# A change to a kernel

A Trainium2 kernel in raw Bass. Each change is traced through the code before it is run; then its result is given, and at the end why.

## The inputs

From the reference program:

~~~python
kernel_name = 'mk_xattn_ffn_d4_seqx_r8_21d7cd'
~~~

The reference program's inputs, by name, type and shape:

~~~text
x: float32 [4, 256, 256]
ctx_2048: float32 [4, 256, 256]
L0_ffn_router_weight: float32 [16, 256]
L0_ffn_router_bias: float32 [16]
L0_ffn_gate_up_proj: float32 [16, 256, 512]
L0_ffn_gate_up_proj_bias: float32 [16, 512]
L0_ffn_down_proj: float32 [16, 256, 256]
L0_ffn_down_proj_bias: float32 [16, 256]
L1_ffn_gate_w: float32 [704, 256]
L1_ffn_up_w: float32 [704, 256]
L1_ffn_down_w: float32 [256, 704]
L1_ffn_gate_s: float32 [704]
L1_ffn_up_s: float32 [704]
L1_ffn_down_s: float32 [256]
L2_xattn_Wi: float32 [768, 16]
L2_xattn_bi: float32 [16]
L2_xattn_Wf: float32 [768, 16]
L2_xattn_bf: float32 [16]
L2_xattn_ln_scale: float32 [256]
L2_ffn_weight: float32 [256, 256]
L2_ffn_bias: float32 [256]
L3_xattn_ln_w: float32 [256]
L3_xattn_ln_b: float32 [256]
L3_xattn_wq: float32 [2048, 256]
L3_xattn_wq_scale: float32 []
L3_xattn_q_in_scale: float32 [256]
L3_xattn_wqx: float32 [2048, 256]
L3_xattn_wqx_scale: float32 []
L3_xattn_qx_in_scale: float32 [256]
L3_xattn_wk: float32 [1024, 256]
L3_xattn_wk_scale: float32 []
L3_xattn_k_in_scale: float32 [256]
L3_xattn_wv: float32 [1024, 256]
L3_xattn_wv_scale: float32 []
L3_xattn_v_in_scale: float32 [256]
L3_xattn_w_kv_x: float32 [2048, 256]
L3_xattn_qln_w: float32 [128]
L3_xattn_qln_b: float32 [128]
L3_xattn_kln_w: float32 [128]
L3_xattn_kln_b: float32 [128]
L3_xattn_qxln_w: float32 [128]
L3_xattn_qxln_b: float32 [128]
L3_xattn_kxln_w: float32 [128]
L3_xattn_kxln_b: float32 [128]
L3_xattn_wproj: float32 [256, 4096]
L3_xattn_proj_w_scale: float32 []
L3_xattn_proj_in_scale: float32 []
L3_xattn_proj_smooth: float32 [4096]
L3_ffn_Wr: float32 [256, 1]
L3_ffn_br: float32 [1]
L3_ffn_W1: float32 [256, 1024]
L3_ffn_b1: float32 [1024]
L3_ffn_W2: float32 [1024, 256]
L3_ffn_b2: float32 [256]
~~~

## The kernel

This version passes the check below. Parts that the changes do not touch are left out, as marked.

~~~python
from contextlib import ExitStack
import concourse.bass as bass
from concourse import mybir
F32 = mybir.dt.float32
F32R = mybir.dt.float32r
BF16 = mybir.dt.bfloat16
U16 = mybir.dt.uint16
I32 = mybir.dt.int32
ALU = mybir.AluOpType
ACT = mybir.ActivationFunctionType
AX = mybir.AxisListType
RMAX = bass.bass_isa.ReduceOp.max
RADD = bass.bass_isa.ReduceOp.add
P = 128
B, S, D = 4, 256, 256
T = B * S // P
KD = D // P
NE, TOPK = 16, 4
INTER = 704
NI = 6
NH, DH = 16, 16
# ... lines 22 to 27 left out
FP8_MAX = 448.0
FP8_MAGIC = 1572864.0
FP8_TINY = 2.0 ** -6
# ... lines 31 to 37 stand in the diff
    _at += _w
NCOL = _at
ROWS = {}
_at = 0
for _n, _w in [("rb", 16), ("ds", D), ("lns", D), ("b2f", D), ("b2", D), ("s_q", 1), ("s_qx", 1), ("s_k", 1),
               ("s_v", 1), ("s_pw", 1), ("s_pi", 1), ("br", 1)]:
# ... lines 44 to 51 stand in the diff
        self.eng, self.sem, self.n = eng, sem, 0
    def do(self, ins):
        ins.then_inc(self.sem, 1)
        self.n += 1
        return self.n
    def sync(self):
        if self.n:
            self.eng.wait_ge(self.sem, self.n)
def build(nc, x_d, ctx_d, ctxT_d, cst_d, cols_d, rows_d, rw_d, guw_d, dw_d, bd_d, gwT_d, uwT_d, dwT_d,
          wif_d, w2T_d, wg_d, wkx_d, wvx_d, wp_d, W1_d, W2_d, out_d):
    ctx_mgr = ExitStack()
    with ctx_mgr:
        def sb(name, shape, dt=F32):
            return ctx_mgr.enter_context(nc.sbuf_tensor(name, shape, dt))
        def sem(name):
            return ctx_mgr.enter_context(nc.semaphore(name))
        x = sb("x", [P, T, D])
        y = sb("y", [P, T, D])
        yT = sb("yT", [P, KD, T * P])
        cx = sb("cx", [P, T, D])
        cxT = sb("cxT", [P, KD, T * P])
        cst = sb("cst", [P, NCST])
        cols = sb("cols", [P, NCOL])
        rows = sb("rows", [P, NROW])
        identb = sb("identb", [P, P], BF16)
        causal = sb("causal", [P, P], BF16)
# ... lines 78 to 81 left out
        with nc.sbuf_tensor("arena", [P, ARENA], F32) as arena:
            pass
        with ExitStack() as second:
            def gr(name, shape):
                return second.enter_context(nc.sbuf_tensor(name, shape, F32R))
# ... lines 87 to 93 left out
        with ExitStack() as third:
            def br(name, shape):
                return third.enter_context(nc.sbuf_tensor(name, shape, F32R))
# ... lines 97 to 100 left out
            third.enter_context(nc.sbuf_tensor("b_space", [P, 19200 - 8192], F32))
# ... lines 102 to 105 left out
        psum = [ctx_mgr.enter_context(nc.psum_tensor(f"bank{i}", [P, 512], F32)) for i in range(8)]
        ident = cst[:, 0:128]
        def col(name, i=0, p=P):
            return cols[0:p, COLS[name][0] + i:COLS[name][0] + i + 1]
        def row(name, p=P):
            return rows[0:p, ROWS[name][0]:ROWS[name][1]]
        class Region:
            def __init__(self, at, end):
                self.at, self.end = at, end
            def take(self, shape, dt=F32):
                n = 1
                for s_ in shape:
                    n *= s_
                words = n if dt == F32 else (n + 1) // 2
                ap = arena[:, self.at:self.at + words]
                self.at += words
                assert self.at <= self.end, (self.at, self.end)
                if dt != F32:
                    ap = ap.bitcast(dt)
                if len(shape) > 1:
                    names = "abcde"[:len(shape)]
                    ap = ap.rearrange("p (%s) -> p %s" % (" ".join(names), " ".join(names)),
                                      **{n_: s_ for n_, s_ in zip(names, shape)})
                return ap
# ... lines 130 to 133 left out
        s_stage = sem("stage_done")
        s_stat, s_rs, s_y = sem("ln_stats"), sem("ln_rstd"), sem("ln_out")
        s_cb = sem("bf16_consts")
        uses, count = {}, [0] * 8
        def plan(key, bank):
            assert key not in uses, key
            uses[key] = (bank, count[bank])
            count[bank] += 1
        def claim(pe, key):
            b_, n = uses[key]
            if n:
                pe.wait_ge(emptied[b_], n)
            return psum[b_]
        def fill(ins, key):
            ins.then_inc(filled[uses[key][0]], 1)
        def take(eng, key):
            b_, n = uses[key]
            eng.wait_ge(filled[b_], n + 1)
            return psum[b_]
        def empty(ins, key):
            ins.then_inc(emptied[uses[key][0]], 1)
        def have(eng, key):
            b_, n = uses[key]
            eng.wait_ge(emptied[b_], n + 1)
        LN = {"n": 0, "dve": 0, "pool": 0}
        def ln_dve(dve, V, k, src, eps):
# ... lines 160 to 166 left out
            for t in range(T):
                dve.tensor_scalar(y[:, t, :], src[:, t, :], mv[:, t, 0:1], rs[:, t:t + 1],
                                  ALU.subtract, ALU.mult).then_inc(s_y, 1)
        def ln_pool(pool, C, k, eps, twice=False):
# ... lines 171 to 216 left out
        def setup_dve(dve, V):
            dve.wait_ge(s_cst, 48)
            V.do(dve.tensor_copy(identb[:, :], ident))
            dve.tensor_copy(causal[:, :], cst[:, 128:256]).then_inc(s_cb, 1)
# ... lines 221 to 362 left out
        def K_tr_act(act, n):
# ... lines 364 to 366 left out
            empty(act.activation(K_chunk(n), o[:, :].rearrange("p (h d) -> p h d", d=P), ACT.Identity,
                                 scale=g_kc[:, 2:3], bias=g_kc[:, 3:4]), ("K", "t", n))
# ... lines 369 to 382 left out
        b_z = sb("b_z", [P, 256])
# ... lines 384 to 388 left out
        def split_y_act(act, half):
            have(act, ("B", "yt", 2 * half))
            have(act, ("B", "yt", 2 * half + 1))
            hs = slice(half * 512, half * 512 + 512)
            act.copy(b_yh[:, :, hs], yT[:, :, hs]).then_inc(s_byh, 1)
        def split_y_dve(dve, half):
            dve.wait_ge(s_byh, half + 1)
            hs = slice(half * 512, half * 512 + 512)
            dve.tensor_tensor(b_yl[:, :, hs], yT[:, :, hs], b_yh[:, :, hs].bitcast(F32), ALU.subtract)\
                .then_inc(s_byl, 1)
        def split_e_act(act, e):
# ... lines 400 to 402 left out
            act.copy(b_wh[e % 2][:, :, :], b_w[e % NWB]).then_inc(s_bwh, 1)
# ... lines 404 to 410 left out
        def split_d_act(act, e):
# ... lines 412 to 414 left out
            act.copy(b_dh[e % 2][:, :, :], b_d[e % NWB]).then_inc(s_bdh, 1)
# ... lines 416 to 458 left out
        def B_pe(pe):
# ... lines 460 to 486 left out
            for i in range(NIT + 2):
                if i < NIT:
# ... lines 489 to 494 left out
                    for d in range(2):
                        for gu in range(2):
# ... lines 497 to 499 left out
                            hs = slice(half * 512, half * 512 + 512)
# ... lines 501 to 525 left out
        def B_act(act):
# ... lines 527 to 533 left out
            act.activation(b_s[:, :, :], b_lg[:, :, :], ACT.Exp).then_inc(s_bex, 1)
            for n in range(11, NK):
                K_raw_act(act, n)
            for i in range(NIT):
# ... lines 538 to 545 left out
                for d in range(2):
# ... lines 547 to 549 left out
                    act.copy(b_hh[i % 3][:, d, :], b_u[:, w, d, :]).then_inc(s_bhh, 1)
                if 2 <= i < NK + 2:
                    K_tr_act(act, i - 2)
        def B_pool(pool, C):
# ... lines 554 to 556 left out
            for i in range(NIT):
# ... lines 558 to 566 left out
                for d in range(2):
# ... lines 568 to 570 left out
                    pool.tensor_tensor(b_hl[i % 3][:, d, :], b_u[:, w, d, :], b_hh[i % 3][:, d, :].bitcast(F32),
                                       ALU.subtract).then_inc(s_bhl, 1)
        def B_dve(dve, V):
# ... lines 574 to 599 left out
            dve.tensor_tensor(lgf, lgf, b_m8[:, :, 0:1].to_broadcast([P, T, NE]), ALU.subtract).then_inc(s_blg, 1)
# ... lines 601 to 613 left out
                m = dve.tensor_scalar(b_g[:, w, d, :], o[:, :], col("bgu", e * 4 + d), 7.0, ALU.add, ALU.min)
# ... lines 615 to 650 left out
                        empty(dve.tensor_copy(b_sT[0:NE, c * 512:c * 512 + 512], o[0:NE, :]), ("B", "sT", c))
# ... lines 652 to 661 left out
                        empty(dve.tensor_tensor(xb, xb, o[:, :], ALU.add), ("B", "bd", c))
# ... lines 663 to 684 left out
        def C_pe(pe):
            pe.wait_ge(s_cb, 1)
            pe.wait_ge(s_cq, 1)
            for c in range(4):
                o = claim(pe, ("C", "qT", c))
                ob = o[:, :].bitcast(BF16)
                for k in range(KD):
                    for h in range(2):
                        m = pe.transpose(ob[:, k * 256 + h * P:k * 256 + h * P + P], c_q[:, 2 * c + h, k, :],
                                         identb[:, :])
                fill(m, ("C", "qT", c))
            for t in range(T):
                o = claim(pe, ("C", "o", t))
                have(pe, ("C", "qT", t // 2))
                for k in range(KD):
                    m = pe.matmul(o[:, k * 256:k * 256 + 256], c_qT[:, k, t * P:t * P + P],
# ... lines 701 to 706 stand in the diff
                               o[:, :].bitcast(BF16)[:, 0:512].rearrange("p (k n) -> p k n", k=KD)), ("C", "qT", c))
        def C_dve(dve, V):
            yb = y[:, :, :].rearrange("p t (k n) -> p (t k) n", k=2)
# ... lines 710 to 717 left out
            V.do(dve.tensor_tensor(c_v.rearrange("p t k n -> p (t k) n"), yb,
                                   c_rx[:, :, :].rearrange(flat).unsqueeze(2).to_broadcast([P, 16, P]), ALU.mult))
# ... lines 720 to 728 left out
            for t in range(T):
# ... lines 730 to 737 left out
                            V.do(m)
                    if k == 0:
                        V.sync()
# ... lines 741 to 750 stand in the diff
        d_o = d_reg.take([2, 512])
        s_dw, s_dsg = sem("d_loaded"), sem("d_sig")
        for b in range(B):
            plan(("D", "yt", b), b)
        di = 4
        for half in range(2):
            for it in range(NI):
                for gu in range(2):
                    plan(("D", "gu", half, it, gu), di % 8)
                    di += 1
            for c in range(2):
                plan(("D", "dn", half, c), di % 8)
                di += 1
        rows_of = [P] * (NI - 1) + [INTER - P * (NI - 1)]
        def D_sp(sp):
            sp.wait_ge(s_stage, 2)
# ... lines 767 to 770 left out
            sp.dma_start(d_dw[0:rows_of[-1], NI - 1, :], dwT_d[(NI - 1) * P:INTER, :]).then_inc(s_dw, 16)
        def D_pe(pe):
            yt_pe(pe, K_D, "D")
            pe.wait_ge(s_dw, 64)
            for half in range(2):
# ... lines 776 to 786 left out
                for c in range(2):
                    key = ("D", "dn", half, c)
                    o = claim(pe, key)
                    pe.wait_ge(emptied[uses[("D", "gu", half, NI - 1, 1)][0]],
# ... lines 791 to 808 left out
        def D_dve(dve, V):
            for half in range(2):
                for it in range(NI):
# ... lines 812 to 815 left out
                    empty(dve.scalar_tensor_tensor(out=d_t[0:r, n % 2, :], in0=o[0:r, :], scalar=col("gs", it, r),
                                                   in1=d_sg[0:r, n % 2, :], op0=ALU.mult, op1=ALU.mult),
                          ("D", "gu", half, it, 0))
                    have(dve, ("D", "gu", half, it, 0))
                    o = take(dve, ("D", "gu", half, it, 1))
                    if half == 1 and it == 0:
                        bk, m_ = uses[("D", "dn", 0, 1)]
                        dve.wait_ge(filled[bk], m_ + 1)
                    empty(dve.scalar_tensor_tensor(out=d_h[0:r, it, :], in0=o[0:r, :], scalar=col("us", it, r),
                                                   in1=d_t[0:r, n % 2, :], op0=ALU.mult, op1=ALU.mult),
                          ("D", "gu", half, it, 1))
                for c in range(2):
                    key = ("D", "dn", half, c)
                    o = take(dve, key)
                    empty(dve.tensor_tensor(d_o[:, c, :].rearrange("p (q d) -> p q d", q=2),
                                            o[:, :].rearrange("p (q d) -> p q d", q=2),
                                            row("ds").unsqueeze(1).to_broadcast([P, 2, D]), ALU.mult), key)
                    have(dve, key)
# ... lines 834 to 859 stand in the diff
        s_e1, s_e2, s_emp, s_eM, s_em = (sem("e_absf"), sem("e_log1p"), sem("e_negM_parts"), sem("e_a_and_m"),
# ... lines 861 to 879 stand in the diff
                    plan(("E", "ld", 4 * s_ + i), ld_bank)
                    ld_bank ^= 1
                for i in range(4):
                    plan(("E", "qk", 4 * s_ + i), 2 + i)
            if s_ >= 6 and s_ % 4 == 2:
                for q in range(2):
                    plan(("E", "hv", s_ // 4 - 1, q), ld_bank)
                    ld_bank ^= 1
            if 1 <= s_ <= NQ and (s_ - 1) % 2 == 0:
                plan(("E", "hT", (s_ - 1) // 2), 6 + (s_ - 1) // 2 % 2)
        def E_sp(sp):
            sp.wait_ge(s_stage, 2)
# ... lines 892 to 953 stand in the diff
                    have(pe, ("E", "hT", 2 * b + 1))
                    for q in range(2):
                        o = claim(pe, ("E", "hv", b, q))
                        for gr in range(4):
                            m = pe.transpose(o[:, gr * P:gr * P + P], e_hT[:, gr, q * P:q * P + P], ident)
                        fill(m, ("E", "hv", b, q))
                if 1 <= s_ <= NQ:
                    c, odd = (s_ - 1) // 2, (s_ - 1) % 2
                    o = psum[uses[("E", "hT", c)][0]]
                    if not odd:
                        claim(pe, ("E", "hT", c))
                    for tb in range(2):
                        for j in range(4 * s_ - 4, 4 * s_):
                            b, h, i = head(j)
                            if tb == 0:
                                have(pe, ("E", "qk", j))
                            r, c0 = 32 * i, 256 * odd
                            m = pe.matmul(o[r:r + 32, c0 + tb * P:c0 + 256], e_v[:, 2 * b + tb, h, :],
                                          e_C[:, j % 8, 256 * tb:256 * tb + 256 - P * tb],
                                          start=(tb == 0), stop=(tb == 1))
                    if odd:
# ... lines 975 to 998 stand in the diff
                    for n in range(4 * s_, 4 * s_ + 4):
                        b, h, _ = head(n)
# ... lines 1001 to 1009 stand in the diff
                        take(act, ("E", "hv", c // 2 - 1, 1))
                    o = take(act, ("E", "hT", c))
                    empty(act.copy(e_hT[:, 2 * (c % 2):2 * (c % 2) + 2, :],
                                   o[:, :].rearrange("p (g s) -> p g s", g=2)), ("E", "hT", c))
                if s_ >= 6 and s_ % 4 == 2:
# ... lines 1015 to 1017 left out
                    for q in range(2):
                        o = take(act, ("E", "hv", b, q))
                        for k in range(2):
                            m = act.copy(e_hs[:, q, k * 256:k * 256 + 256].rearrange("p (i r c) -> p i r c", i=4, r=2),
# ... lines 1022 to 1082 stand in the diff
                V.do(dve.tensor_scalar(e_n[:, :, :], e_n[:, :, :], 1e-6, None, ALU.add))
                V.sync()
                V.do(dve.reciprocal(e_n[:, :, :], e_n[:, :, :]))
                V.sync()
                for q in range(2):
                    V.do(dve.tensor_tensor(e_h[:, q, :, :], hv[:, q, :, 0:DH],
                                           e_n[:, q, :].unsqueeze(2).to_broadcast([P, NH, DH]), ALU.mult))
# ... lines 1090 to 1102 left out
            def post_b(b):
# ... lines 1104 to 1109 left out
                V.do(dve.tensor_tensor(h2, h2, row("lns").unsqueeze(1).to_broadcast([P, 2, D]), ALU.mult))
                V.sync()
                V.do(dve.tensor_tensor(x[:, 2 * b:2 * b + 2, :], x[:, 2 * b:2 * b + 2, :], h2, ALU.add))
            for s_ in range(NQ + 6):
                if s_ < NQ:
                    if s_ >= 2:
                        used_C(dve, s_ - 2)
                    for n in range(4 * s_, 4 * s_ + 4):
                        have(dve, ("E", "ld", n))
                        o = take(dve, ("E", "qk", n))
# ... lines 1120 to 1132 stand in the diff
                C.sync()
                pool.tensor_tensor(e_r[:, :, :].rearrange("p q h -> p (q h)"),
                                   e_r[:, :, :].rearrange("p q h -> p (q h)"), mhalf[:, :], ALU.pow)\
                    .then_inc(s_er, 1)
        f_reg = Region(0, 14800)
# ... lines 1138 to 1153 left out
        def F_sp(sp):
            sp.wait_ge(s_stage, 5)
# ... lines 1156 to 1160 left out
        def F_pe(pe):
            pe.wait_ge(s_gwv, 48)
# ... lines 1163 to 1193 left out
        def F_act(act):
            act.wait_ge(s_stage, 5)
# ... lines 1196 to 1258 left out
        cw_flat = cw_q[:, :, :, :, :].rearrange("p k b m n -> p (k b m n)")
# ... lines 1260 to 1280 left out
        s_gw, s_gwp, s_gwv = sem("g_weights_loaded"), sem("g_projection_loaded"), sem("g_cross_v_weights_loaded")
# ... lines 1282 to 1317 left out
        def G_cross_sp(sp, part):
            if part == 0:
                sp.dma_start(arena[:, 40400:41424], wvx_d[:, 0, :]).then_inc(s_gwv, 16)
                sp.dma_start(cw_flat.bitcast(F32), wvx_d[:, 1, :]).then_inc(s_gwv, 16)
            else:
                sp.dma_start(g_wvx, wvx_d).then_inc(s_gwv, 16)
# ... lines 1324 to 1329 left out
        def cross_v_pe(pe, b, w0, w1):
            for tt in range(2):
                for half in range(2):
                    key = ("V", b, tt, half)
                    o = claim(pe, key)
                    t0 = b * 256 + tt * P
                    pe.matmul(o[:, :], cxT[:, 0, t0:t0 + P], w0[:, half * 512:half * 512 + 512], start=True, stop=False)
                    fill(pe.matmul(o[:, :], cxT[:, 1, t0:t0 + P], w1[:, half * 512:half * 512 + 512], start=False,
                                   stop=True), key)
        def cross_v_act(act, b):
            for tt in range(2):
                for half in range(2):
                    key = ("V", b, tt, half)
                    o = take(act, key)
                    if b == 3:
                        take(act, ("V", 3, 1, 1))
                    empty(act.copy(g_vx[2 * b + tt][:, half * 512:half * 512 + 512], o[:, :]), key)
# ... lines 1347 to 1360 left out
        def split_w_act(act, g, parts):
            act.wait_ge(s_gw, 16 * (g + 1))
            act.wait_ge(s_gcw, 2 * (g + 1))
            for c0, cw, v in G_PARTS[parts]:
                for k in range(KD):
                    act.activation(g_wh[g % 2][:, k, c0:c0 + cw], g_wr[:, k, c0:c0 + cw], ACT.Identity,
                                   scale=col("sc_" + v, k)).then_inc(s_gwh, 1)
        def split_w_dve(dve, g, parts):
            dve.wait_ge(s_gw, 16 * (g + 1))
            for n in range(4)[parts]:
                c0, cw, v = G_PARTS[n]
                for k in range(KD):
                    dve.wait_ge(s_gwh, 8 * g + 2 * n + k + 1)
                    dve.scalar_tensor_tensor(out=g_wl[g % 2][:, k, c0:c0 + cw], in0=g_wr[:, k, c0:c0 + cw],
                                             scalar=col("sc_" + v, k), in1=g_wh[g % 2][:, k, c0:c0 + cw].bitcast(F32),
                                             op0=ALU.mult, op1=ALU.subtract).then_inc(s_gwl, 1)
        def split_p_act(act, g):
# ... lines 1378 to 1380 left out
            act.copy(g_ph[g % 2][:, :, :], g_wpr).then_inc(s_gph, 1)
# ... lines 1382 to 1489 left out
        def G_yt_act(act, b):
            o = take(act, ("G", "yt", b))
            for d in range(KD):
                m = act.activation(yT[:, d, b * 256:b * 256 + 256], o[:, d * 256:d * 256 + 256], ACT.Identity,
                                   scale=col("lnw", d), bias=col("lnb", d))
            empty(m, ("G", "yt", b))
        def G_scale_act(act, half):
            have(act, ("G", "yt", 2 * half))
            have(act, ("G", "yt", 2 * half + 1))
            for v in range(4):
                if half == 1:
                    act.wait_ge(s_gq, v + 1)
                for d in range(KD):
                    act.activation(g_tmp[v][:, d, :], yT[:, d, half * 512:half * 512 + 512], ACT.Identity,
                                   scale=g_rc[:, 2 * v + d:2 * v + d + 1]).then_inc(s_gv1, 1)
        def G_act(act):
# ... lines 1506 to 1512 left out
            for i in range(NG + 3):
# ... lines 1514 to 1522 left out
                if i < NG:
# ... lines 1524 to 1526 left out
                    for tt in range(2):
                        m = act.activation(g_v[i % 3][:, tt, :], o[:, tt * 256 + P:tt * 256 + 2 * P], ACT.Identity,
                                           scale=row("s_v"))
                    m.then_inc(s_gva, 1)
                if 0 <= i - 1 < NG:
# ... lines 1532 to 1536 left out
                    for c in range(4):
                        act.wait_ge(s_gnb, 4 * j + c + 1)
                        o = psum[uses[("G", "sc", j, c)][0]]
                        for st in range(2):
                            m = act.activation(g_p[:, c, st, :], o[:, st * 256:st * 256 + 256], ACT.Exp,
                                               bias=g_mx[j % 2][:, 2 * c + st:2 * c + st + 1],
                                               accum_out=g_sm[j % 2][:, 2 * c + st:2 * c + st + 1])
                        empty(m, ("G", "sc", j, c))
                if i < NG:
# ... lines 1546 to 1549 left out
                    for tt in range(2):
                        s_ = tt * 5 + 4
                        m = act.activation(g_n[:, s_, :], o[:, tt * 256:tt * 256 + P], ACT.Identity,
                                           scale=g_rs[i % 2][:, s_:s_ + 1])
# ... lines 1554 to 1685 left out
        def G_round_pool(pool, half):
            for v in range(4):
# ... lines 1688 to 1690 left out
                pool.tensor_tensor(xs_, g_f[n % 2], g_mb[n % 2], ALU.subtract).then_inc(s_gx, 1)
        def G_pool(pool, C):
            pool.wait_ge(s_gk, 1)
            G_round_pool(pool, 0)
            for i in range(NG + 3):
                if i >= 3:
# ... lines 1697 to 1701 left out
                    pool.tensor_tensor(cat, g_o[j % 2], g_om, ALU.subtract).then_inc(s_gc, 1)
# ... lines 1703 to 1753 left out
        def H_sp(sp):
            sp.wait_ge(s_stage, 7)
# ... lines 1756 to 1814 left out
        def H_act(act):
            yt_act(act, "H")
            act.wait_ge(s_hmx, 1)
            act.activation(h_ew[0:B, :], h_lg[0:B, :], ACT.Exp).then_inc(s_hex, 1)
# ... lines 1819 to 1824 left out
        def H_dve(dve, V):
# ... lines 1826 to 1845 left out
            dve.tensor_scalar(h_lg[b4, :], h_lg[b4, :], h_m8[b4, 0:1], None, ALU.subtract).then_inc(s_hmx, 1)
# ... lines 1847 to 1898 left out
        def _(sp):
            sp.dma_start(x[:, :, :], x_d.rearrange("b (h p) d -> p (b h) d", p=P)).then_inc(s_x, 16)
            sp.dma_start(cst[:, :], cst_d).then_inc(s_cst, 16)
            sp.dma_start(cols[:, :], cols_d).then_inc(s_cst, 16)
            sp.dma_start(rows[:, :], rows_d.partition_broadcast(P)).then_inc(s_cst, 16)
            sp.dma_start(cx[:, :, :], ctx_d.rearrange("b (h p) d -> p (b h) d", p=P)).then_inc(s_ctx, 16)
            sp.dma_start(cxT[:, :, :], ctxT_d).then_inc(s_ctxT, 16)
# ... lines 1906 to 1914 left out
            sp.wait_ge(s_stage, 8)
# ... lines 1916 to 1918 left out
        def _(pe):
# ... lines 1920 to 1930 left out
        def _(act):
# ... lines 1932 to 1942 left out
        def _(dve):
            V = Chain(dve, s_dve)
            def done():
                V.sync()
                dve.tensor_copy(b_n[:, 1:2], mv[:, 0, 0:1]).then_inc(s_stage, 1)
# ... lines 1948 to 1960 left out
        def _(pool):
            C = Chain(pool, s_pool)
            setup_pool(pool, C)
            ln_pool(pool, C, K_A, EPS)
            ctx_quant_pool(pool, C)
            K_centre_pool(pool)
# ... lines 1967 to 1973 stand in the diff
            E_pool(pool, C)
            ln_pool(pool, C, K_F, EPS)
            F_pool(pool, C)
# ... lines 1977 to 1979 left out
_OUTS = [((4, 256, 256), "float32")]
def _layout(i):
    import numpy as np
    def c(a):
        return np.ascontiguousarray(a)
    def kxm(w):
        return c(w.reshape(w.shape[0] // P, P, w.shape[1]).transpose(1, 0, 2))
    def column(v, n):
        v = np.asarray(v).reshape(-1)
# ... lines 1989 to 1994 stand in the diff
    cst[:, 0:128] = np.eye(P)
    r = np.arange(P)
    cst[:, 128:256] = np.where(r[None, :] >= r[:, None], 0.0, -BIG)
# ... lines 1998 to 2009 stand in the diff
          "smooth": column(i["L3_xattn_proj_smooth"], 32), "Wr": column(i["L3_ffn_Wr"], 2),
          "b1": column(i["L3_ffn_b1"], NF)}
    for s, l in (("q", "q"), ("k", "k"), ("qx", "qx"), ("kx", "kx")):
        cv[s + "w"] = column(i[f"L3_xattn_{l}ln_w"], 1)
        cv[s + "b"] = column(i[f"L3_xattn_{l}ln_b"], 1)
    cols = np.zeros((P, NCOL), np.float32)
# ... lines 2016 to 2027 left out
    wg = np.concatenate([heads(i["L3_xattn_wq"], 2), heads(i["L3_xattn_wqx"], 2), heads(i["L3_xattn_wk"], 1),
                         heads(i["L3_xattn_wv"], 1)], axis=2)
    wp = i["L3_xattn_wproj"].T.reshape(2, G, 2, HD, D).transpose(1, 3, 0, 2, 4).reshape(G, HD, 4, D)
    return [
        i["x"], ctx, kxm(ctx.reshape(B * S, D).T), cst, cols, rows,
        kxm(i["L0_ffn_router_weight"].T),
        c(gu.reshape(NE, KD, P, 4 * P).transpose(0, 2, 1, 3)),
# ... lines 2035 to 2041 stand in the diff
    ]
def kernel(**inputs):
    import numpy as _np
# ... lines 2045 to 2049 left out
    for n, a in enumerate(_layout(inputs)):
# ... lines 2051 to 2059 left out
~~~

## The check

Each version is built for the chip and then run in the instruction-level simulator with its race detector on. The run must end, and the outputs must be finite and agree with the reference within bounds. A version can fail by a data race, a semaphore race, a deadlock, NaN or inf, wrong values, a read of memory that it has not written, or a refusal by the build. The simulator fills memory that was never written with NaN and refuses most reads of bytes that still belong to an earlier tile.

## Change 1, to the kernel above

~~~diff
--- before.py
+++ after.py
@@ -31,7 +31,7 @@
 BIG = 1e30
 COLS = {}
 _at = 0
-for _n, _w in [("bgu", 64), ("gs", NI), ("us", NI), ("bi", 1), ("bf", 1), ("lnw", 2), ("lnb", 2),
+for _n, _w in [("bgu", 64), ("gs", NI), ("us", NI), ("bif", 2), ("lnw", 2), ("lnb", 2),
                ("sc_q", 2), ("sc_qx", 2), ("sc_k", 2), ("sc_v", 2), ("qw", 1), ("qb", 1), ("kw", 1), ("kb", 1),
                ("qxw", 1), ("qxb", 1), ("kxw", 1), ("kxb", 1), ("smooth", 32), ("Wr", 2), ("b1", NF)]:
     COLS[_n] = (_at, _at + _w)
@@ -44,8 +44,8 @@
     ROWS[_n] = (_at, _at + _w)
     _at += _w
 NROW = _at
-CST = {"ident": (0, 128), "causal": (128, 256), "parity": (256, 258), "iota": (258, 290), "head": (290, 306)}
-NCST = 312
+CST = {"ident": (0, 128), "causal": (128, 256), "parity": (256, 258), "iota": (258, 290), "head": (290, 306), "odd": (312, 314)}
+NCST = 314
 ARENA = 41500
 class Chain:
     def __init__(self, eng, sem):
@@ -701,6 +701,7 @@
                                   cw_q[:, k, t // 2, :, :].rearrange("p a n -> p (a n)"), start=True, stop=True)
                 fill(m, ("C", "o", t))
         def C_act(act):
+            E_prep_act(act)
             for c in range(4):
                 o = take(act, ("C", "qT", c))
                 empty(act.copy(c_qT[:, :, c * 256:c * 256 + 256],
@@ -741,10 +742,11 @@
                 empty(m, ("C", "o", t))
             for t in range(T):
                 have(dve, ("C", "o", t))
-        d_reg = Region(14800, 27600)
+        d_reg = Region(7616, 11968)
         d_gw = d_reg.take([KD, INTER])
         d_uw = d_reg.take([KD, INTER])
         d_dw = d_reg.take([NI, D])
+        d_reg = Region(16100, 27600)
         d_h = d_reg.take([NI, 512])
         d_sg = d_reg.take([2, 512])
         d_t = d_reg.take([2, 512])
@@ -834,26 +836,27 @@
                     t = half * 4 + 2 * c
                     xb = x[:, t:t + 2, :].rearrange("p t d -> p (t d)")
                     V.do(dve.tensor_tensor(xb, xb, d_o[:, c, :], ALU.add))
-        e_reg = Region(0, 14800)
-        e_cm = e_reg.take([8, 256])
+        e_reg = Region(0, 16064)
         e_v = e_reg.take([T, NH, 32])
         e_sel = e_reg.take([NH, P], BF16)
         e_mp = e_reg.take([T * P], BF16)
-        e_wif = e_reg.take([6, 32])
+        e_wif = e_reg.take([6, 64])
         e_hT = e_reg.take([4, 256])
-        e_reg2 = Region(14800, 27600)
-        e_i = e_reg2.take([T * P])
-        e_f = e_reg2.take([T * P])
-        e_l = e_reg2.take([T * P])
-        e_F = e_reg2.take([T * P])
-        e_M = e_reg2.take([T * P])
+        e_hs = e_reg.take([2, 512])
+        e_reg.at = 11968
+        e_cm = [e_reg.take([KD, T * P]) for _ in range(2)]
+        e_reg2 = Region(16064, 27600)
+        e_if = e_reg2.take([2, 256])
+        e_l = e_reg2.take([256])
+        e_F = e_reg2.take([256])
+        e_M = e_reg2.take([256])
+        e_p = [e_reg2.take([256], BF16) for _ in range(3)]
         e_D = e_reg2.take([8, 384])
         e_C = e_reg2.take([8, 384])
         e_h = e_reg2.take([2, NH, DH])
         e_q = e_reg2.take([2, NH, DH])
-        e_hs = e_l.rearrange("p (q n) -> p q n", q=2)
-        e_aT = sb("e_aT", [P, T, NH])
-        e_em = sb("e_em", [P, T, NH])
+        e_aT = sb("e_aT", [P, 2, P])
+        e_em = sb("e_em", [P, 2, P])
         e_n = sb("e_n", [P, 2, NH])
         e_r = sb("e_r", [P, 2, NH])
         s_eprep, s_wif = sem("e_ctx_prepared"), sem("e_weights_loaded")
@@ -861,19 +864,21 @@
                                          sem("e_exp_m"))
         s_ev, s_er = sem("e_head_var"), sem("e_head_rstd")
         NB = B * NH
+        E_PREP = 12
+        for n in range(4):
+            plan(("V", 0, n // 2, n % 2), n)
+        for gi_ in range(2):
+            plan(("E", "g", gi_), 4 + gi_)
         for b in range(B):
             plan(("E", "yt", b), b)
-        for half in range(2):
-            for gi_ in range(2):
-                plan(("E", "g", half, gi_), 4 + 2 * half + gi_)
-        for n in range(8):
-            plan(("V", 2 * (n // 4), n // 2 % 2, n % 2), 1 + n % 3)
-        plan(("E", "tr"), 0)
+        for n in range(4):
+            plan(("V", 2, n // 2, n % 2), n)
+        plan(("E", "tr"), 6)
         NQ = NB // 4
         def head(n):
             b, quad, i = n // NH, n % NH // 4, n % 4
             return b, 8 * (quad // 2) + 2 * i + quad % 2, i
-        ld_bank = 1
+        ld_bank = 0
         for s_ in range(NQ + 3):
             if s_ < NQ:
                 for i in range(4):
@@ -892,62 +897,75 @@
             sp.dma_start(e_wif, wif_d).then_inc(s_wif, 16)
             sp.wait_ge(s_stage, 3)
             G_cross_sp(sp, 0)
-        def E_prep_pool(pool, C):
-            pool.wait_ge(s_stage, 2)
-            C.do(pool.memset(e_v, 1.0))
-            C.do(pool.memset(e_mp, 0.0))
-            C.sync()
+        def E_prep_act(act):
+            act.wait_ge(s_stage, 2)
+            act.activation(e_v[:, :, :, DH:32], cxT[:, :, :].rearrange("p k (t h c) -> p (k t) h c", t=4, h=NH),
+                           ACT.Identity, scale=0.0, bias=1.0).then_inc(s_eprep, 1)
             for t in range(T):
-                C.do(pool.tensor_copy(e_v[:, t, :, 0:DH], cx[:, t, :].rearrange("p (h c) -> p h c", c=DH)))
-            pool.tensor_copy(e_sel[0:96, :, :], cst[0:96, 296:312].unsqueeze(2).to_broadcast([96, NH, P]))\
-                .then_inc(s_eprep, 1)
+                act.copy(e_v[:, t, :, 0:DH], cx[:, t, :].rearrange("p (h c) -> p h c", c=DH)).then_inc(s_eprep, 1)
+            act.copy(e_sel[0:96, :, :], cst[0:96, 296:312].unsqueeze(2).to_broadcast([96, NH, P])).then_inc(s_eprep, 1)
+            for odd in range(2):
+                act.activation(e_cm[odd], cxT[:, :, :], ACT.Identity, scale=cst[:, 312 + odd:313 + odd])\
+                    .then_inc(s_eprep, 1)
         def E_pe(pe):
+            pe.wait_ge(s_gwv, 32)
+            pe.wait_ge(s_eprep, E_PREP)
+            cross_v_pe(pe, 0, arena[:, 40400:41424], cw_flat.bitcast(F32))
+            pe.wait_ge(s_wif, 16)
+            def gates(k, gi_, b, src):
+                o = psum[uses[("E", "g", gi_)][0]]
+                return pe.matmul(o[32 * b:32 * b + 32, 0:256], e_wif[:, k, 32 * gi_:32 * gi_ + 32],
+                                 src[:, k % KD, b * 256:b * 256 + 256], start=(k == KD), stop=(k == 1))
+            for gi_ in range(2):
+                claim(pe, ("E", "g", gi_))
+                for k in range(KD, 6):
+                    for b in range(B):
+                        gates(k, gi_, b, cxT)
             yt_pe(pe, K_E, "E")
-            pe.wait_ge(s_wif, 16)
-            for half in range(2):
-                have(pe, ("E", "yt", 2 * half))
-                have(pe, ("E", "yt", 2 * half + 1))
-                for gi_ in range(2):
-                    o = claim(pe, ("E", "g", half, gi_))
-                    for k in range(6):
-                        src = yT[:, k, :] if k < KD else cxT[:, k % KD, :]
-                        m = pe.matmul(o[0:NH, :], e_wif[:, k, gi_ * NH:gi_ * NH + NH],
-                                      src[:, half * 512:half * 512 + 512], start=(k == 0), stop=(k == 5))
-                    fill(m, ("E", "g", half, gi_))
-            pe.wait_ge(s_gwv, 32)
-            for b in (0, 2):
-                cross_v_pe(pe, b, arena[:, 40400:41424], cw_flat.bitcast(F32))
+            for b in range(B):
+                have(pe, ("E", "yt", b))
+            for gi_ in (1, 0):
+                for k in range(KD):
+                    for b in range(B):
+                        m = gates(k, gi_, b, yT)
+                fill(m, ("E", "g", gi_))
+            cross_v_pe(pe, 2, arena[:, 40400:41424], cw_flat.bitcast(F32))
             o = claim(pe, ("E", "tr"))
             pe.wait_ge(s_eM, 1)
-            for w, src in enumerate((e_i, e_f)):
-                for t in range(T):
-                    m = pe.transpose(o[:, (w * T + t) * NH:(w * T + t) * NH + NH], src[0:NH, t * P:t * P + P],
-                                     ident[0:NH, 0:NH])
+            for w in range(2):
+                for tb in range(2):
+                    m = pe.transpose(o[:, (w * 2 + tb) * P:(w * 2 + tb) * P + P], e_if[:, w, tb * P:tb * P + P], ident)
             fill(m, ("E", "tr"))
-            pe.wait_ge(s_emp, 1)
-            pe.wait_ge(s_eprep, 1)
+            def ld(n):
+                b, h, _ = head(n)
+                o = claim(pe, ("E", "ld", n))
+                pe.matmul(o[:, 0:256], e_sel[0:96, h, :], e_mp[0:96, b * 256:b * 256 + 256],
+                          start=True, stop=False, skip_group_check=True)
+                pe.matmul(o[:, 256:384], e_sel[0:96, h, :], e_mp[0:96, b * 256 + P:b * 256 + 256],
+                          start=False, stop=False, skip_group_check=True)
+                pe.matmul(o[:, 0:P], identb[:, :], causal[:, :], start=False, stop=False, skip_group_check=True)
+                fill(pe.matmul(o[:, 256:384], identb[:, :], causal[:, :], start=False, stop=True,
+                               skip_group_check=True), ("E", "ld", n))
             for s_ in range(NQ + 3):
                 if s_ < NQ:
-                    for n2 in (4 * s_, 4 * s_ + 2):
-                        for n in (n2, n2 + 1):
-                            b, h, _ = head(n)
-                            o = claim(pe, ("E", "ld", n))
-                            pe.matmul(o[:, 0:256], e_sel[0:96, h, :], e_mp[0:96, b * 256:b * 256 + 256],
-                                      start=True, stop=False, skip_group_check=True)
-                            pe.matmul(o[:, 256:384], e_sel[0:96, h, :], e_mp[0:96, b * 256 + P:b * 256 + 256],
-                                      start=False, stop=False, skip_group_check=True)
-                            pe.matmul(o[:, 0:P], identb[:, :], causal[:, :], start=False, stop=False,
-                                      skip_group_check=True)
-                            fill(pe.matmul(o[:, 256:384], identb[:, :], causal[:, :], start=False, stop=True,
-                                           skip_group_check=True), ("E", "ld", n))
-                        for n in (n2, n2 + 1):
-                            b, h, _ = head(n)
-                            o = claim(pe, ("E", "qk", n))
-                            pe.wait_ge(s_ecm, n + 1)
-                            for tb in range(2):
-                                m = pe.matmul(o[:, 256 * tb:256 * tb + 256 - P * tb], e_cm[:, n % 8, tb * P:tb * P + P],
-                                              yT[:, h // 8, b * 256 + tb * P:b * 256 + 256], start=True, stop=True)
-                            fill(m, ("E", "qk", n))
+                    quad = range(4 * s_, 4 * s_ + 4)
+                    if s_ % 4 == 0:
+                        pe.wait_ge(s_emp, 3 * (s_ // 4) + 3)
+                    for n in quad[0:2]:
+                        ld(n)
+                    for n in quad:
+                        claim(pe, ("E", "qk", n))
+                    for tb in range(2):
+                        for n in quad:
+                            b, h, i = head(n)
+                            st = slice(32 * i, 32 * i + 32)
+                            m = pe.matmul(psum[uses[("E", "qk", n)][0]][:, 256 * tb:256 * tb + 256 - P * tb],
+                                          e_cm[h % 2][st, h // 8, b * 256 + tb * P:b * 256 + tb * P + P],
+                                          yT[st, h // 8, b * 256 + tb * P:b * 256 + 256], start=True, stop=True)
+                            if tb == 1:
+                                fill(m, ("E", "qk", n))
+                    for n in quad[2:4]:
+                        ld(n)
                 if s_ >= 6 and s_ % 4 == 2:
                     b = s_ // 4 - 1
                     have(pe, ("E", "hT", 2 * b))
@@ -975,24 +993,23 @@
                         fill(m, ("E", "hT", c))
                     else:
                         m.then_inc(s_ehv, 1)
-        s_ehv, s_ecm = sem("e_quad_used"), sem("e_ctx_masked")
+        s_ehv, s_ep = sem("e_quad_used"), sem("e_negM_rows")
         def used_C(eng, quad):
             if quad % 2:
                 take(eng, ("E", "hT", quad // 2))
             else:
                 eng.wait_ge(s_ehv, quad // 2 + 1)
         def E_act(act):
+            cross_v_act(act, 0)
             yt_act(act, "E")
             act.wait_ge(s_e1, 1)
-            act.activation(e_l[0:NH, :], e_l[0:NH, :], ACT.Exp, scale=-1.0).then_inc(s_e2, 1)
+            act.activation(e_l, e_l, ACT.Exp, scale=-1.0).then_inc(s_e2, 1)
             act.wait_ge(s_e2, 1)
-            act.activation(e_l[0:NH, :], e_l[0:NH, :], ACT.Ln, bias=1.0).then_inc(s_e2, 1)
-            act.wait_ge(s_eprep, 1)
-            cross_v_act(act, 0)
+            act.activation(e_l, e_l, ACT.Ln, bias=1.0).then_inc(s_e2, 1)
             cross_v_act(act, 2)
             o = take(act, ("E", "tr"))
             act.wait_ge(s_em, 1)
-            empty(act.activation(e_em[:, :, :], o[:, P:256].rearrange("p (t h) -> p t h", h=NH), ACT.Exp,
+            empty(act.activation(e_em[:, :, :], o[:, 256:512].rearrange("p (t n) -> p t n", t=2), ACT.Exp,
                                  scale=-1.0), ("E", "tr"))
             for s_ in range(NQ + 3):
                 if s_ < NQ:
@@ -1001,9 +1018,9 @@
                         if n >= 8:
                             have(act, ("E", "qk", n - 8))
                         o = take(act, ("E", "ld", n))
-                        act.activation(e_D[:, n % 8, 0:256], o[:, 0:256], ACT.Exp, bias=e_aT[:, 2 * b, h:h + 1])
+                        act.activation(e_D[:, n % 8, 0:256], o[:, 0:256], ACT.Exp, bias=e_aT[:, 0, 32 * b + h:32 * b + h + 1])
                         empty(act.activation(e_D[:, n % 8, 256:384], o[:, 256:384], ACT.Exp,
-                                             bias=e_aT[:, 2 * b + 1, h:h + 1]), ("E", "ld", n))
+                                             bias=e_aT[:, 1, 32 * b + h:32 * b + h + 1]), ("E", "ld", n))
                 if s_ >= 3 and s_ % 2 == 1 and (s_ - 3) // 2 < 2 * B:
                     c = (s_ - 3) // 2
                     if c >= 2:
@@ -1022,61 +1039,43 @@
                                          o[:, k * 256:k * 256 + 256].rearrange("p (r i c) -> p i r c", r=2, i=4))
                         empty(m, ("E", "hv", b, q))
         def E_dve(dve, V):
-            def mask_ctx(quad):
-                for n in range(4 * quad, 4 * quad + 4):
-                    b, h, _ = head(n)
-                    dve.tensor_scalar(e_cm[:, n % 8, :], cxT[:, h // 8, b * 256:b * 256 + 256],
-                                      cst[:, 256 + h % 8:257 + h % 8], None, ALU.mult).then_inc(s_ecm, 1)
-            mask_ctx(0)
-            mask_ctx(1)
-            h16 = slice(0, NH)
-            for half in range(2):
-                hs = slice(half * 512, half * 512 + 512)
-                for gi_, (dst, bias) in enumerate(((e_i, "bi"), (e_f, "bf"))):
-                    o = take(dve, ("E", "g", half, gi_))
-                    empty(dve.tensor_scalar(dst[h16, hs], o[h16, :], col(bias, 0, NH), None, ALU.add),
-                          ("E", "g", half, gi_))
-            for half in range(2):
-                have(dve, ("E", "g", half, 0))
-                have(dve, ("E", "g", half, 1))
-            dve.scalar_tensor_tensor(out=e_l[h16, :], in0=e_f[h16, :], scalar=-1.0, in1=e_f[h16, :],
-                                     op0=ALU.mult, op1=ALU.max).then_inc(s_e1, 1)
+            for gi_ in (1, 0):
+                o = take(dve, ("E", "g", gi_))
+                empty(dve.tensor_scalar(e_if[:, gi_, :], o[:, 0:256], col("bif", gi_), None, ALU.add), ("E", "g", gi_))
+                have(dve, ("E", "g", gi_))
+                if gi_ == 1:
+                    dve.scalar_tensor_tensor(out=e_l, in0=e_if[:, 1, :], scalar=-1.0, in1=e_if[:, 1, :],
+                                             op0=ALU.mult, op1=ALU.max).then_inc(s_e1, 1)
             dve.wait_ge(s_e2, 2)
-            V.do(dve.scalar_tensor_tensor(out=e_l[h16, :], in0=e_f[h16, :], scalar=0.0, in1=e_l[h16, :],
-                                          op0=ALU.min, op1=ALU.subtract))
-            V.sync()
-            for b in range(B):
-                bs = slice(b * 256, b * 256 + 256)
-                V.do(dve.tensor_tensor_scan(e_F[h16, bs], b_z[h16, :], e_l[h16, bs], 0.0, ALU.add, ALU.add))
-            V.sync()
-            V.do(dve.tensor_tensor(e_i[h16, :], e_i[h16, :], e_F[h16, :], ALU.subtract))
-            V.sync()
-            for b in range(B):
-                bs = slice(b * 256, b * 256 + 256)
-                V.do(dve.tensor_tensor_scan(e_M[h16, bs], e_i[h16, bs], e_i[h16, bs], -3e38, ALU.max, ALU.max))
-            V.sync()
-            dve.tensor_tensor(e_f[h16, :], e_F[h16, :], e_M[h16, :], ALU.add).then_inc(s_eM, 1)
-            dve.wait_ge(s_eprep, 1)
-            V.do(dve.tensor_scalar(e_mp[0:NH, :], e_M[h16, :], -1.0, None, ALU.mult))
-            V.sync()
-            V.do(dve.scalar_tensor_tensor(out=e_l[h16, :], in0=e_M[h16, :], scalar=-1.0, in1=e_mp[0:NH, :],
-                                          op0=ALU.mult, op1=ALU.subtract))
-            V.sync()
-            V.do(dve.tensor_copy(e_mp[32:32 + NH, :], e_l[h16, :]))
-            V.do(dve.tensor_copy(e_F[h16, :].bitcast(BF16)[:, 0:T * P], e_l[h16, :]))
-            V.sync()
-            V.do(dve.tensor_tensor(e_l[h16, :], e_l[h16, :], e_F[h16, :].bitcast(BF16)[:, 0:T * P], ALU.subtract))
-            V.sync()
-            dve.tensor_copy(e_mp[64:64 + NH, :], e_l[h16, :]).then_inc(s_emp, 1)
+            V.do(dve.scalar_tensor_tensor(out=e_l, in0=e_if[:, 1, :], scalar=0.0, in1=e_l, op0=ALU.min,
+                                          op1=ALU.subtract))
+            V.sync()
+            V.do(dve.tensor_tensor_scan(e_F, b_z[:, :], e_l, 0.0, ALU.add, ALU.add))
+            V.sync()
+            V.do(dve.tensor_tensor(e_if[:, 0, :], e_if[:, 0, :], e_F, ALU.subtract))
+            V.sync()
+            V.do(dve.tensor_tensor_scan(e_M, e_if[:, 0, :], e_if[:, 0, :], -3e38, ALU.max, ALU.max))
+            V.sync()
+            dve.tensor_tensor(e_if[:, 1, :], e_F, e_M, ALU.add).then_inc(s_eM, 1)
+            V.do(dve.tensor_scalar(e_p[0], e_M, -1.0, None, ALU.mult))
+            V.sync()
+            V.do(dve.scalar_tensor_tensor(out=e_l, in0=e_M, scalar=-1.0, in1=e_p[0], op0=ALU.mult, op1=ALU.subtract))
+            V.sync()
+            V.do(dve.tensor_copy(e_p[1], e_l))
+            V.sync()
+            dve.tensor_tensor(e_p[2], e_l, e_p[1], ALU.subtract).then_inc(s_ep, 1)
+            dve.wait_ge(s_ep, 1)
+            for p in range(3):
+                dve.tensor_copy(e_mp[32 * p:32 * p + 32, 0:256], e_p[p][0:32, :]).then_inc(s_emp, 1)
             o = take(dve, ("E", "tr"))
-            dve.tensor_copy(e_aT[:, :, :], o[:, 0:P].rearrange("p (t h) -> p t h", h=NH)).then_inc(s_em, 1)
+            dve.tensor_copy(e_aT[:, :, :], o[:, 0:256].rearrange("p (t n) -> p t n", t=2)).then_inc(s_em, 1)
             have(dve, ("E", "tr"))
             def post_a(b):
                 have(dve, ("E", "hv", b, 0))
                 have(dve, ("E", "hv", b, 1))
                 hv = e_hs.rearrange("p q (h c) -> p q h c", c=32)
                 V.do(dve.scalar_tensor_tensor(out=e_n[:, :, :], in0=hv[:, :, :, DH], scalar=-1.0,
-                                              in1=e_em[:, 2 * b:2 * b + 2, :], op0=ALU.mult, op1=ALU.max))
+                                              in1=e_em[:, :, 32 * b:32 * b + NH], op0=ALU.mult, op1=ALU.max))
                 V.sync()
                 V.do(dve.tensor_tensor(e_n[:, :, :], hv[:, :, :, DH], e_n[:, :, :], ALU.max))
                 V.sync()
@@ -1120,13 +1119,18 @@
                         empty(dve.scalar_tensor_tensor(out=e_C[:, n % 8, :], in0=o[:, 0:384], scalar=0.25,
                                                        in1=e_D[:, n % 8, :], op0=ALU.mult, op1=ALU.mult),
                               ("E", "qk", n))
-                if s_ + 2 < NQ:
-                    mask_ctx(s_ + 2)
                 if s_ >= 7 and s_ % 4 == 3:
                     post_a(s_ // 4 - 1)
                 if s_ >= 9 and s_ % 4 == 1:
                     post_b(s_ // 4 - 2)
         def E_pool(pool, C):
+            pool.wait_ge(s_ep, 1)
+            for b in range(1, B):
+                for p in range(3):
+                    pool.wait_ge(s_emp, 3 * b + p)
+                    pool.tensor_copy(e_mp[32 * p:32 * p + 32, b * 256:b * 256 + 256], e_p[p][32 * b:32 * b + 32, :])\
+                        .then_inc(s_emp, 1)
+            pool.wait_ge(s_emp, 3 * B)
             for b in range(B):
                 pool.wait_ge(s_ev, b + 1)
                 C.do(pool.tensor_scalar(e_r[:, :, :], e_r[:, :, :], 1.0 / DH, 1e-6, ALU.mult, ALU.add))
@@ -1967,7 +1971,6 @@
             ln_pool(pool, C, K_B, EPS)
             B_pool(pool, C)
             ln_pool(pool, C, K_C, EPS)
-            E_prep_pool(pool, C)
             centre_w_pool(pool, 0)
             ln_pool(pool, C, K_D, EPS)
             ln_pool(pool, C, K_E, EPS)
@@ -1989,6 +1992,12 @@
         full = np.zeros((n * P,), np.float32)
         full[:v.size] = v
         return full.reshape(n, P).T
+    def strips(*vs):
+        full = np.zeros((P, len(vs)), np.float32)
+        for n, v in enumerate(vs):
+            for b in range(B):
+                full[32 * b:32 * b + NH, n] = v
+        return full
     i = {k: np.asarray(v) for k, v in i.items()}
     ctx = i["ctx_2048"]
     cst = np.zeros((P, NCST), np.float32)
@@ -1998,12 +2007,14 @@
     cst[:, 256:264] = (r // DH)[:, None] == np.arange(8)[None, :]
     cst[:, 264:296] = np.arange(32)[None, :]
     cst[:, 296:312] = (r % 32)[:, None] == np.arange(16)[None, :]
+    cst[:, 312:314] = (r // DH % 2)[:, None] == np.arange(2)[None, :]
+    pad = np.zeros((3 * D, 32 - NH), np.float32)
     gu = i["L0_ffn_gate_up_proj"]
     gu = np.concatenate([gu[..., 0::2], gu[..., 1::2]], axis=-1)
     bgu = i["L0_ffn_gate_up_proj_bias"]
     bgu = np.concatenate([bgu[..., 0::2], bgu[..., 1::2]], axis=-1)
     cv = {"bgu": column(bgu, 64), "gs": column(i["L1_ffn_gate_s"], NI), "us": column(i["L1_ffn_up_s"], NI),
-          "bi": column(i["L2_xattn_bi"], 1), "bf": column(i["L2_xattn_bf"], 1),
+          "bif": strips(i["L2_xattn_bi"], i["L2_xattn_bf"]),
           "lnw": column(i["L3_xattn_ln_w"], 2), "lnb": column(i["L3_xattn_ln_b"], 2),
           "sc_q": column(i["L3_xattn_q_in_scale"], 2), "sc_qx": column(i["L3_xattn_qx_in_scale"], 2),
           "sc_k": column(i["L3_xattn_k_in_scale"], 2), "sc_v": column(i["L3_xattn_v_in_scale"], 2),
@@ -2035,7 +2046,7 @@
         c(i["L0_ffn_down_proj"].reshape(NE, KD, P, D).transpose(0, 2, 1, 3)),
         i["L0_ffn_down_proj_bias"],
         kxm(i["L1_ffn_gate_w"].T), kxm(i["L1_ffn_up_w"].T), c(i["L1_ffn_down_w"].T),
-        kxm(np.concatenate([i["L2_xattn_Wi"], i["L2_xattn_Wf"]], axis=1)),
+        kxm(np.concatenate([i["L2_xattn_Wi"], pad, i["L2_xattn_Wf"], pad], axis=1)),
         kxm(i["L2_ffn_weight"].T),
         c(wg.reshape(G, KD, P, 768).transpose(0, 2, 1, 3)), kxm(kv[:G * HD].T), kxm(kv[G * HD:].T), c(wp),
         kxm(i["L3_ffn_W1"]), kxm(i["L3_ffn_W2"]),
~~~

### Trace

1. Hunks in order.
- COLS: `bi`,`bf` (1+1) become `bif` (2). CST/NCST: 312 becomes 314.
- C_act gains `E_prep_act(act)`.
- D weights move to arena words 7616..11968, D activations to 16100 and up.
- E buffers are re-laid. `e_cm` becomes two full masked copies, `e_if`/`e_l`/`e_F`/`e_M`/`e_p` are 256 wide, and `e_aT`/`e_em` become [P,2,128].
- PSUM plans: V0 on banks 0-3, gates on 4 and 5, yt on 0-3, V2 on 0-3, tr on 6, ld starting at 0.
- E_prep moves from Pool to ACT, with 12 increments expected.
- E_pe: strip gates, whole-tile transposes, row-tiled qk.
- `s_ecm` goes and `s_ep` comes.
- E_act, E_dve and E_pool follow; host layout adds strips, pads and the odd mask.

2. Arena sums, in words. `e_v` 8*16*32=4096, `e_sel` to 5120, `e_mp` to 5632, `e_wif` 384 to 6016, `e_hT` to 7040, `e_hs` to 8064. Then `.at = 11968`, and two `e_cm` of 2048 end at 16064, equal to the limit, so the assert holds. D weights: 1408+1408+1536 = 4352, and 7616+4352 = 11968. D activations: 16100+3072+3*1024 = 22244. e_reg2: 512+256*3 to 17344, `e_p` to 17728, `e_D` to 20800, `e_C` to 23872, `e_h`/`e_q` to 24896. All fit.

3. `e_hs` (7040..8064) lies over `d_gw` (7616..9024). Is it written while D reads? Its writer is the ACT copy at s_=6, after `take(act, ("E","hv",...))`, a PE fill that comes after all D matmuls in PE order. No conflict. `e_if` at 16064 lies over `d_h` at 16100. DVE writes `e_if` after a gates fill, again behind D's matmuls. `e_cm` ends at 16064, below `d_h`.

4. During C, ACT now writes 0..5120 and 11968..16064, and SP writes 7616..11968. The old version wrote 2048..7872 and 14800..19152 at the same stage. Do C's buffers sit in 0..2048 or 7872..14800? The lines that place `c_q`, `c_qT` and `c_v` are left out, so this stays open; no printed line puts them there. B's buffers are finished, since both writers wait for `s_stage` 2.

5. E_prep_act operands. `e_v[:, :, :, DH:32]` is [P,8,16,16]; the source cxT regroups 2*1024 as (2*4),16,16, so the shapes agree, and scale 0 plus bias 1 gives 1. The copies fill columns 0:16, disjoint. Increments: 1+8+1+2 = 12 = `E_PREP`, all on ACT, and `pe.wait_ge(s_eprep, E_PREP)` precedes every PE use. Is cxT loaded for ACT? The wait on `s_ctxT` is in left-out lines. The old Pool code read cx at the same stage with no local wait, but that says nothing about cxT on ACT. A residual doubt remains.

6. The memset of `e_mp` is gone. PE reads rows 0:96 of all 1024 columns. DVE writes `e_mp[32 * p:32 * p + 32, 0:256]` for p=0,1,2: 96 rows. Pool writes the same rows for b=1,2,3. Rows 16..31 of a strip come from `e_p`, fed by padded zero weights and zero bias: F runs to about -177, M to +177, finite. `e_sel` is zero there in effect, because (r%32)==h never holds for r%32 over 15. No NaN times zero.

7. `s_emp` counts. DVE gives 1,2,3. Pool b=1: waits 3, incs to 4; waits 4, to 5; waits 5, to 6. For b=3 it waits 9, 10, 11 and ends at 12. PE waits `3 * (s_ // 4) + 3`: 3 at s_=0, 6 at 4, 9 at 8, 12 at 12. Each value has exactly one set of predecessors, since Pool starts only after DVE's three. `s_ep` is one increment, with DVE and Pool waiting. `e_p[0]` and `e_p[1]` are each followed by V.sync. Pool has no PSUM operand here. Its copies move between 32-partition blocks; the Trainium skill gives each Pool core its own 16 partitions for ordinary compute and states no rule for a copy whose input and output start apart. That is a mild legality doubt.

8. Gates. `o[32 * b:32 * b + 32, 0:256]`, weights 32 columns wide (0:32 for i, 32:64 for f; host concat 16+16+16+16 = 64). k=2 starts, 3,4,5 accumulate, then k=0 and k=1 with stop. Four groups are open in one bank. The PSUM page of the Trainium skill says the written bits clear per bank and 32-partition quadrant, and each b owns one quadrant, so no start clears another. V0 and yt use banks 0-3 meanwhile. The fill on b=3,k=1 covers the rest because matmuls complete in program order (TensorE page). All 128 partitions are written before DVE reads `o[:, 0:256]`.

9. DVE chain. gi_=1: take, add, `have`, then |f| into `e_l`, inc `s_e1`. ACT does Exp, waits `s_e2` 1, Ln; DVE waits 2. The scans run on [P,256], one batch per strip, so no carry crosses batches. `b_z[:, :]` is now read on 128 partitions instead of 16. Its declaration is [P,256], its memset is left out. If that filled only 16 rows, a read of memory that it has not written would follow; nothing printed says so.

10. Transposes: four 128x128 fill 512 columns of bank 6. `e_aT` takes 0:256 and `e_em` 256:512, ordered by `s_em`. Indices 32b+h match `strips` and the gate layout. `e_em[:, :, 32b:32b+NH]` is [P,2,16], matching `e_n`.

11. qk. head: h = 8*(quad//2)+2i+quad%2. For quad 1, i=3: h=7, whose channels are rows 112..128; `st` is 96..128 and mask odd=1 keeps 112..128. For quad 2, i=0: h=8, chunk 1, rows 0..32, mask 0 keeps 0..16. Right. Four row tiles run together; the PSUM page warns against different row tiles in one bank. They write `2 + i`: banks 2,3,4,5, all separate, and tb 0 and 1 of one n share a row tile. Two starts in one bank use disjoint columns (0:256, 256:384), and nothing accumulates afterwards.

12. Slot cycle: ld n0→bank 0, n1→1, then qk, then n2→0 after ACT empties n0. ACT needs `have(qk, n-8)`, two quads earlier, already issued. DVE empties qk n2 only after ld n2, but PE issues ld n2 without claiming another qk first. The next quad's claim comes later. At s_=6, hv claims 0 and 1 in planned order. tr (bank 6) precedes hT 0. No cycle. V0 comes first in PE and in ACT before yt, as planned.

13. SBUF growth: `e_aT` and `e_em` each gain 512 bytes, cst 8. The total cannot be formed from printed lines.

14. Weighing: no fault on printed lines. Doubts include the C buffer placement, cxT on ACT, the zero fill of `b_z`, and Pool's shifted copies. The riskiest new access is PE reading `e_mp` without the memset, closed by the 32-row copies and `pe.wait_ge(s_emp, 3 * (s_ // 4) + 3)`. The forecast is a pass.

Verdict before the run: it passes the check (chance of passing: 77 in 100).

### Result

The version passed the check. It also gave the right result on a Trainium2 chip.

## Why change 1 passed

A near version failed with a data race:

~~~text
RaceCondition: Serialization hazard (Pool instruction with Q7 core 0 reading SBUF partitions 64-79 then Pool instruction with Q7 core 4 reading SBUF partitions 64-79): the earlier instruction is Pool instruction #133 and engine Pool is only synchronized with Pool instructions through #130 when the current instruction issues; two Q7 cores both reading, or both writing, the same 16 SBUF partitions at the same time can corrupt data and hang the Pool engine (seen on trn2 hardware). Make the Pool engine wait for the earlier instruction's completion before it issues the current one.
Earlier instruction:
[cut]
~~~

From that version to this one:

~~~diff
--- before.py
+++ after.py
@@ -1127,9 +1127,9 @@
             pool.wait_ge(s_ep, 1)
             for b in range(1, B):
-                if b == 1:
-                    pool.wait_ge(s_emp, 3)
                 for p in range(3):
+                    pool.wait_ge(s_emp, 3 * b + p)
                     pool.tensor_copy(e_mp[32 * p:32 * p + 32, b * 256:b * 256 + 256], e_p[p][32 * b:32 * b + 32, :])\
                         .then_inc(s_emp, 1)
+            pool.wait_ge(s_emp, 3 * B)
             for b in range(B):
                 pool.wait_ge(s_ev, b + 1)
~~~

The most fragile place is `E_pool`, where nine copies of 32 partitions precede full-width work. Pool cores count from an operand's start partition. A copy from `e_p[p][32 * b:32 * b + 32, :]` with b=2 starts at 64, so core 0 reads 64-79. The following `tensor_scalar` on `e_r[:, :, :]` starts at 0, so its core 4 reads 64-79. The skill's GPSIMD page says consecutive Pool instructions are no barrier between cores; the message adds that two cores reading the same 16 partitions is itself a hazard.

The near version waited only for `s_emp` 3 before the copies. The increment of `s_ev` stands in left-out lines; if it follows batch 0's result on DVE, the later `pool.wait_ge(s_ev, b + 1)` reaches back through DVE to PE, which for that result had needed only `s_emp` 6, the end of the b=1 copies. That fits "only synchronized with Pool instructions through #130"; #133 is then likely the last b=2 copy and the later instruction likely the `e_r` one, though the cut message names neither.

Here `pool.wait_ge(s_emp, 3 * B)` waits for 12: three DVE and nine Pool increments. All copies are complete before `e_r` is read. The per-copy waits `3 * b + p` order the copies among themselves, and at b=3 they already cover the b=2 copies, the likely #133; in the copies, core 0 always takes the first 16 of a 32-block, so the copies do not collide with each other, and the final wait adds the last copy, whose core 0 reads 96-111, as core 6 of the `e_r` work does. That wait alone was not run.

The trace in hindsight. The forecast was right. Step 7 came nearest: it counted `s_emp` correctly and ended at 12, but never asked what the final `3 * B` wait is for, nor compared the copies' cores with those of the `e_r` work. It left only a "mild legality doubt". Step 14 then named the `e_mp` read as riskiest, not this hazard. Recounted, one list is incomplete: step 4 gives SP's writes at that stage as 7616..11968, but `sp.dma_start(e_wif, wif_d)` also follows only `sp.wait_ge(s_stage, 2)` and writes 5632..6016. Those words lie inside the range that the old version wrote, so the question of step 4 stays the same. Steps 4, 5 and 9 rested on left-out lines: the placement of C's buffers, the wait on `s_ctxT` and the fill of `b_z`. The pass settles these for the checker, as it does the legality of Pool copies between partition blocks; the right result on the chip agrees.

To carry over. When Pool copies on a partition slice are followed by Pool work with another start partition, count the cores from each operand's start.
